# A change to a kernel

A Trainium2 kernel in Tile for eight cores. Each change is traced through the code before it is run; then its result is given, and at the end why.

## The inputs

From the reference program:

~~~python
kernel_name = 'mk_xattn_ffn_d1_seqx_r4_634ee4'
~~~

The reference program's inputs, by name, type and shape, before any split over the cores:

~~~text
x: bfloat16 [16, 128, 1024]
ctx_4096: bfloat16 [16, 128, 1024]
L0_xattn_Wq_d: bfloat16 [1024, 128]
L0_xattn_W_qk: bfloat16 [128, 1024]
L0_xattn_Wkv_d: bfloat16 [1024, 64]
L0_xattn_Wv_u: bfloat16 [64, 1024]
L0_ffn_route_w: bfloat16 [8, 1024]
L0_ffn_A: bfloat16 [8, 16, 1024]
L0_ffn_Bw: bfloat16 [8, 1024, 16]
~~~

## The kernel

This version passes the check below.

~~~python
import concourse.tile as tile
from concourse import mybir, bass, masks
from concourse.libnrt import (
    PhysicalAddress,
    TRN2_NUM_CORES_PER_NODE as NODE,
    get_dma_mask_from_physical,
    logical_to_physical_core_id,
)
BF = mybir.dt.bfloat16
F32 = mybir.dt.float32
F32R = mybir.dt.float32r
U32 = mybir.dt.uint32
AF = mybir.ActivationFunctionType
ALU = mybir.AluOpType
AX = mybir.AxisListType
ENG = mybir.EngineType
ALL = ("core_a", "core_b", "hbm")
E = 1024
EPS = 1e-5
MU, NW = 136, 266
SCHEDULE = """
ident G
tx1A P 0
st0A V
tx0A P 1
st1A V
agA V
tc1A P 2
srmA G
bmA P 3
tc0A P 4
cs P 5
veA V
ex1A S
ex0A V
pwA G
wd G
ec1A S
ncs V
ec0A V
brA P 6
bmsA S
st1B S
cqA P 7
tA V
ckA P 0
cqTA V
st0B S
q0A P 1
q1A P 2
ckTA V
tx0B P 3
ssaB G
eq0A V
tx1B P 5
eq1A S
ex0B V
ex1B V
vA P 4 7
ssbB G
s0A P 6 0
ev1A S
pt P 1
ev0A S
z0A P 3 2
m00A V
m01A V
mnB P 5
tc0B P 7
srmB V
n00A P
veB V
s1A P 6 4
wm S
tc1B P 1
pwB G
bmB P 0
ec0B S
n01A P
cqB P 5
x00A S
m10A V
brB P 7
z1A P 3 6
m11A V
bmsB S
tB V
n10A P
a00A P 0
x01A S
cqTB V
ec1B S
r00A V
pb G
x10A S
a01A P 2
r01A V
u00A V
u01A V
n11A P
q0B P 4
wall N
a10A P 5
x11A S
eq0B S
ckB P 1
ckTB S
r10A V
a11A P 7
q1B P 3
y01A V
u10A V
y00A G
r11A V
s0B P 0 6
y10A G
eq1B S
ws P 2
yt0A P 4
u11A V
m01B V
s1B P 1 5
m00B V
w0A S
m10B V
y11A G
z0B P 7 3
ey0A S
yt1A P 6
w1A S
n00B P
sscA G
ey1A V
x00B S
h0A P 0
vB P 4 1
h1A P
ews S
m11B V
ev0B S
lgA V
n01B P
ssdA G
vfA V
x01B S
mxA V
z1B P 6 7
n10B P
rvA V
a00B P 2
miA V
rs0A P 5
rs1A P 4
gmA V
gA V
r00B V
whA V
x10B S
a01B P 0
wtA P 3
u00B V
r01B V
ev1B S
n11B P
ewtA V
a10B P 6
y00B V
u01B V
x11B S
r10B V
f1A P
f0A P
a11B P 2
o1A V
r11B V
y01B V
yt0B P 1
u11B V
o0A S
u10B V
y11B V
w0B S
ey0B S
y10B V
w1B S
yt1B P 3
sscB G
ey1B V
h0B P 0
ssdB G
h1B P
lgB V
rs1B P 7
rs0B P 4
vfB V
mxB V
rvB V
miB V
gmB V
gB V
whB V
wtB P 5
ewtB V
f0B P
o0B V
f1B P
o1B S
"""
def input_shard_spec():
    return {
        "x": (ALL, None, None),
        "ctx_4096": (ALL, None, None),
        "L0_ffn_route_w": (None, ALL),
        "L0_ffn_A": (None, None, ALL),
        "L0_ffn_Bw": (None, ALL, None),
    }
def phys(lg, parity):
    return logical_to_physical_core_id(lg, parity, trn_type="TRN2")
def flat(ap):
    return ap.rearrange("p a b -> p (a b)")
def kernel(tc, ins, outs):
    nc = tc.nc
    out = outs[0]
    x, ctx = ins["x"], ins["ctx_4096"]
    V, S, G, T = nc.vector, nc.scalar, nc.gpsimd, nc.tensor
    def copy(eng, dst, src):
        if eng == "S":
            S.copy(dst, src)
        else:
            {"V": V, "G": G}[eng].tensor_copy(dst, src)
    with tc.sbuf_pool(name="sb", bufs=1) as sb, tc.psum_pool(name="ps", bufs=1) as pp:
        def tl(name, shape, dt=F32):
            return sb.tile(list(shape), dt, name=name)
        xs = [tl(f"x{b}", [128, 1024], BF) for b in range(2)]
        cs = [tl(f"c{b}", [128, 1024], BF) for b in range(2)]
        wq = tl("wq", [128, 8, 128], BF)
        wkv = tl("wkv", [128, 8, 64], BF)
        wqk = tl("wqk", [128, 1024], BF)
        wv = tl("wv", [128, 512], BF)
        a_in = tl("a_in", [128, 128], BF)
        r_in = tl("r_in", [8, 128], BF)
        b_in = tl("b_in", [128, 8, 16], BF)
        wq_src = ins["L0_xattn_Wq_d"].rearrange("(h p c) l -> p h c l", h=2, c=4)
        wkv_src = ins["L0_xattn_Wkv_d"].rearrange("(h p c) l -> p h c l", h=2, c=4)
        ld = nc.sync.dma_start
        for h in range(2):
            ld(out=xs[0][:, 512 * h : 512 * h + 512], in_=x[0, :, 512 * h : 512 * h + 512])
        for h in range(2):
            ld(out=cs[0][:, 512 * h : 512 * h + 512], in_=ctx[0, :, 512 * h : 512 * h + 512])
        ld(out=wq[:].rearrange("p (h c) l -> p h (c l)", h=2), in_=wq_src.rearrange("p h c l -> p h (c l)"))
        ld(out=wkv[:].rearrange("p (h c) l -> p h (c l)", h=2), in_=wkv_src.rearrange("p h c l -> p h (c l)"))
        ld(out=wqk[:], in_=ins["L0_xattn_W_qk"][:, :])
        ld(out=xs[1][:], in_=x[1])
        ld(out=wv[0:64, :], in_=ins["L0_xattn_Wv_u"][:, 0:512])
        ld(out=wv[64:128, :], in_=ins["L0_xattn_Wv_u"][:, 512:1024])
        ld(out=r_in[:], in_=ins["L0_ffn_route_w"][:, :])
        ld(out=a_in[:], in_=ins["L0_ffn_A"].rearrange("e r d -> (e r) d"))
        ld(out=b_in[:], in_=ins["L0_ffn_Bw"].rearrange("e o r -> o e r"))
        ld(out=cs[1][:], in_=ctx[1])
        ident = tl("ident", [128, 128], BF)
        identr = tl("identr", [128, 128], F32R)
        ones = tl("ones", [128, 512], BF)
        pm = tl("pm", [128, 2], BF)
        half = tl("half", [128, 1])
        iota8 = tl("iota8", [128, 8], U32)
        warm = tl("warm", [128, 1])
        wkv2 = tl("wkv2", [128, 8, 2, 64], BF)
        ncs = tl("ncs", [128, 1])
        wmine = tl("wmine", [128, NW], BF)
        wall = tl("wall", [128, 8, NW], BF)
        wsm = tl("wsm", [128, 136])
        vt = [tl(f"vt{b}", [128, 16, 65], BF) for b in range(2)]
        recv = [[tl(f"recv{b}{h}", [128, 8, 512], BF) for h in range(2)] for b in range(2)]
        outt = [[tl(f"outt{b}{h}", [128, 512], BF) for h in range(2)] for b in range(2)]
        coll = tc.collective(
            replica_groups=[list(range(8))],
            shared_outs=[wall[:], *[recv[b][h][:] for b in range(2) for h in range(2)]],
            sems=5,
        )
        with coll as cc:
            class Stages:
                def __init__(s, b):
                    s.b = b
                    s.n = 0
                    t = lambda name, shape, dt=F32: tl(f"{name}{b}", shape, dt)
                    s.xT, s.cT, s.qT, s.yT = (t(n, [128, 8, 128], BF) for n in ("xT", "cT", "qT", "yT"))
                    s.stats, s.mv = t("stats", [128, 12]), t("mv", [128, 2])
                    s.sq, s.ss, s.ve, s.rs = t("sq", [128, 2]), t("ss", [128, 2]), t("ve", [128, 1]), t("rs", [128, 1], F32R)
                    s.mean = t("mean", [128, 1], F32R)
                    s.mb, s.t1 = t("mb", [128, 128]), t("tt", [128, 128])
                    s.cqT, s.ckT = t("cqT", [128, 128], BF), t("ckT", [128, 128], BF)
                    s.y1 = t("y1", [128, 1024], BF)
                    s.sq2, s.ss2, s.ve2, s.rv = t("sqb", [128, 2]), t("ssb", [128, 2]), t("veb", [128, 1]), t("rv", [128, 1])
                    s.t2, s.m8, s.i8, s.g = t("t2", [128, 136]), t("m8", [128, 8]), t("i8", [128, 8], U32), t("g", [128, 8])
                    s.gm, s.wh, s.whT = t("gm", [128, 1]), t("wh", [128, 8, 16], BF), t("whT", [128, 128], BF)
                    s.nm = {k: t("nm" + k, [128, 4], BF) for k in ("00", "01", "10", "11")}
                    s.ex = {k: t("ex" + k, [128, 4, 128], BF) for k in s.nm}
                    s.rc = {k: t("rc" + k, [128, 4, 1]) for k in s.nm}
                    s.un = {k: t("un" + k, [128, 4, 64], BF) for k in s.nm}
                    s.p = {}
                def bank(s, key, k, shape=(128, 512), dt=F32):
                    s.p[key] = pp.tile(list(shape), dt, name=f"p{key}_{s.b}", tag=f"bank{k}")
                    return s.p[key]
                def do_ident(s, e, bk):
                    pass
                do_wall = do_ident
                def do_cs(s, e, bk):
                    p = s.bank("cs", bk[0])
                    for c in range(8):
                        T.matmul(p[:, 0:1], lhsT=wq[:, c, :], rhs=ones[:, 0:1], start=c == 0, stop=c == 7)
                def do_ncs(s, e, bk):
                    V.tensor_scalar(out=ncs[:], in0=s.p["cs"][:, 0:1], scalar1=-1.0, scalar2=None, op0=ALU.mult)
                def do_wd(s, e, bk):
                    G.tensor_copy(wkv2[:], wkv[:].unsqueeze(2).to_broadcast([128, 8, 2, 64]))
                def do_pt(s, e, bk):
                    p = s.bank("pt", bk[0], (128, 264), BF)
                    T.transpose(p[:, 0:8], r_in[:], ident[0:8, 0:8])
                    T.transpose(p[:, 8:136], a_in[:], ident[:])
                    T.transpose(p[:, 136:264], flat(b_in[:]), ident[:])
                def do_wm(s, e, bk):
                    copy(e, wmine[:, 0:136], s.p["pt"][:, 0:136])
                    copy(e, wmine[:, 138:NW], s.p["pt"][:, 136:264])
                def do_pb(s, e, bk):
                    inc = cc.remote_dma_broadcast_einops(wall[:], wmine[:], remote_sem=cc.sems[4], repeat="R p f -> S p R f")
                    cc.wait_inc(cc.sems[4], inc, acquire=[wall[:]])
                def do_ws(s, e, bk):
                    p = s.bank("ws", bk[0])
                    for c in range(8):
                        T.matmul(p[:, 0:136], lhsT=ones[:, 0:128], rhs=wall[:, c, 0:136], start=c == 0, stop=c == 7)
                def do_ews(s, e, bk):
                    copy(e, wsm[:], s.p["ws"][:, 0:136])
                def trans(s, key, src, h, bk):
                    p = s.bank(key, bk[0], (128, 512), BF)
                    for c in range(4):
                        T.transpose(p[:, c * 128 : (c + 1) * 128], src[:, 512 * h + c : 512 * h + 512 : 4], ident[:])
                def do_tx(s, e, bk, h):
                    s.trans(f"tx{h}", xs[s.b], h, bk)
                def do_ex(s, e, bk, h):
                    copy(e, flat(s.xT[:, 4 * h : 4 * h + 4, :]), s.p[f"tx{h}"][:])
                def do_tc(s, e, bk, h):
                    s.trans(f"tc{h}", cs[s.b], h, bk)
                def do_ec(s, e, bk, h):
                    copy(e, flat(s.cT[:, 4 * h : 4 * h + 4, :]), s.p[f"tc{h}"][:])
                def do_st(s, e, bk, h):
                    src = xs[s.b][:, 512 * h : 512 * h + 512]
                    if e == "V":
                        V.bn_stats(out=s.stats[:, 6 * h : 6 * h + 6], in_=src)
                    else:
                        junk = tl(f"junk{s.b}{h}", [128, 512], BF)
                        S.activation(junk[:], src, AF.Square, accum_out=s.sq[:, h : h + 1])
                def do_ag(s, e, bk):
                    V.bn_aggr(out=s.mv[:], in_=s.stats[:])
                def sums(s, ss, sq, stage):
                    if stage == 0:
                        G.tensor_tensor(out=ss[:, 0:1], in0=sq[:, 0:1], in1=sq[:, 1:2], op=ALU.add)
                    else:
                        G.tensor_scalar(out=ss[:, 1:2], in0=ss[:, 0:1], scalar1=1.0 / E, scalar2=EPS, op0=ALU.mult, op1=ALU.add)
                def do_ssa(s, e, bk):
                    s.sums(s.ss, s.sq, 0)
                def do_ssb(s, e, bk):
                    s.sums(s.ss, s.sq, 1)
                def do_mn(s, e, bk):
                    p = s.bank("mn", bk[0])
                    for c in range(8):
                        T.matmul(p[:, 0:2], lhsT=s.xT[:, c, :], rhs=pm[:], start=c == 0, stop=c == 7)
                def do_srm(s, e, bk):
                    copy(e, s.mean[:], s.mv[:, 0:1] if s.b == 0 else s.p["mn"][:, 0:1])
                def var(s, dst, ss, p):
                    V.scalar_tensor_tensor(out=dst[:], in0=p[:, 1:2], scalar=p[:, 0:1], in1=ss[:, 1:2], op0=ALU.mult, op1=ALU.add)
                def do_ve(s, e, bk):
                    if s.b == 0:
                        V.tensor_scalar(out=s.ve[:], in0=s.mv[:, 1:2], scalar1=EPS, scalar2=None, op0=ALU.add)
                    else:
                        s.var(s.ve, s.ss, s.p["mn"])
                def do_pw(s, e, bk):
                    G.tensor_tensor(out=s.rs[:], in0=s.ve[:], in1=half[:], op=ALU.pow)
                def spread(s, key, col, bk):
                    p = s.bank(key, bk[0])
                    T.matmul(p[:, 0:128], lhsT=col[:].to_broadcast([128, 128]), rhs=identr[:], start=True, stop=True)
                def do_bm(s, e, bk):
                    s.spread("bm", s.mean, bk)
                def do_bms(s, e, bk):
                    copy(e, s.mb[:], s.p["bm"][:, 0:128])
                def do_br(s, e, bk):
                    s.spread("br", s.rs, bk)
                def do_cq(s, e, bk):
                    p = s.bank("cq", bk[0])
                    for c in range(8):
                        T.matmul(p[:, 0:128], lhsT=wq[:, c, :], rhs=s.xT[:, c, :], start=c == 0, stop=c == 7)
                def do_t(s, e, bk):
                    V.scalar_tensor_tensor(out=s.t1[:], in0=s.mb[:], scalar=ncs[:], in1=s.p["cq"][:, 0:128], op0=ALU.mult, op1=ALU.add)
                def do_cqT(s, e, bk):
                    V.tensor_tensor(out=s.cqT[:], in0=s.t1[:], in1=s.p["br"][:, 0:128], op=ALU.mult)
                def do_q(s, e, bk, h):
                    p = s.bank(f"q{h}", bk[0])
                    for i in range(4):
                        j = 128 * (4 * h + i)
                        T.matmul(p[:, i * 128 : i * 128 + 128], lhsT=wqk[:, j : j + 128], rhs=s.cqT[:], start=True, stop=True)
                def do_eq(s, e, bk, h):
                    copy(e, flat(s.qT[:, 4 * h : 4 * h + 4, :]), s.p[f"q{h}"][:])
                def do_ck(s, e, bk):
                    p = s.bank("ck", bk[0])
                    for c in range(8):
                        T.matmul(p[:, 0:128], lhsT=wkv2[:, c, :, :].rearrange("p t l -> p (t l)"), rhs=s.cT[:, c, :], start=c == 0, stop=c == 7)
                def do_ckT(s, e, bk):
                    copy(e, s.ckT[:], s.p["ck"][:, 0:128])
                def do_v(s, e, bk):
                    for h in range(2):
                        sl = slice(64 * h, 64 * h + 64)
                        T.matmul(s.bank(f"v{h}", bk[h])[:], lhsT=s.ckT[sl, :], rhs=wv[sl, :], start=True, stop=True)
                def do_ev(s, e, bk, h):
                    copy(e, vt[s.b][:, 8 * h : 8 * h + 8, 0:64], s.p[f"v{h}"][:].rearrange("p (h d) -> p h d", d=64))
                def do_s(s, e, bk, h):
                    ps = [s.bank(f"s{h}{p}", bk[p]) for p in range(2)]
                    for i in range(4):
                        for p in range(2):
                            sl = slice(64 * p, 64 * p + 64)
                            T.matmul(ps[p][:, i * 128 : i * 128 + 128], lhsT=s.qT[sl, 4 * h + i, :], rhs=s.ckT[sl, :], start=True, stop=True)
                def do_z(s, e, bk, h):
                    for p in range(2):
                        sl = slice(64 * p, 64 * p + 64)
                        T.matmul(s.bank(f"z{h}{p}", bk[p])[:], lhsT=s.ckT[sl, :], rhs=flat(s.qT[sl, 4 * h : 4 * h + 4, :]), start=True, stop=False)
                def do_m(s, e, bk, h, p):
                    k = f"{h}{p}"
                    V.tensor_reduce(out=s.nm[k][:], in_=s.p["s" + k][:].rearrange("p (h k) -> p h k", k=128), axis=AX.X, op=ALU.max, negate=True)
                def do_n(s, e, bk, h, p):
                    k = f"{h}{p}"
                    for i in range(4):
                        T.matmul(
                            s.p["z" + k][:, i * 128 : i * 128 + 128],
                            lhsT=s.nm[k][:, i : i + 1].to_broadcast([128, 128]),
                            rhs=ident[:],
                            start=False,
                            stop=i == 3,
                        )
                def do_x(s, e, bk, h, p):
                    k = f"{h}{p}"
                    S.activation(flat(s.ex[k][:]), s.p["z" + k][:], AF.Exp, scale=0.125)
                def do_a(s, e, bk, h, p):
                    k = f"{h}{p}"
                    u = s.bank("u" + k, bk[0], (128, 4, 65))
                    for i in range(4):
                        T.matmul(u[:, i, :], lhsT=s.ex[k][:, i, :], rhs=vt[s.b][:, 2 * (4 * h + i) + p, :], start=True, stop=True)
                def do_r(s, e, bk, h, p):
                    k = f"{h}{p}"
                    V.reciprocal(s.rc[k][:], s.p["u" + k][:, :, 64:65])
                def do_u(s, e, bk, h, p):
                    k = f"{h}{p}"
                    V.tensor_tensor(out=s.un[k][:], in0=s.p["u" + k][:, :, 0:64], in1=s.rc[k][:].to_broadcast([128, 4, 64]), op=ALU.mult)
                def do_y(s, e, bk, h, p):
                    y1v, xv = (a[:].rearrange("p (a t d) -> p a t d", t=2, d=64)[:, 4 * h : 4 * h + 4, p, :] for a in (s.y1, xs[s.b]))
                    {"V": V, "G": G}[e].tensor_tensor(out=y1v, in0=s.un[f"{h}{p}"][:], in1=xv, op=ALU.add)
                def do_w(s, e, bk, h):
                    junk = tl(f"junky{s.b}{h}", [128, 512], BF)
                    S.activation(junk[:], s.y1[:, 512 * h : 512 * h + 512], AF.Square, accum_out=s.sq2[:, h : h + 1])
                def do_ssc(s, e, bk):
                    s.sums(s.ss2, s.sq2, 0)
                def do_ssd(s, e, bk):
                    s.sums(s.ss2, s.sq2, 1)
                def do_yt(s, e, bk, h):
                    p = s.bank(f"yt{h}", bk[0], (128, 512), BF)
                    for c in range(4):
                        o = 512 * h + 128 * c
                        T.transpose(p[:, c * 128 : (c + 1) * 128], s.y1[:, o : o + 128], ident[:])
                def do_ey(s, e, bk, h):
                    copy(e, flat(s.yT[:, 4 * h : 4 * h + 4, :]), s.p[f"yt{h}"][:])
                def do_h(s, e, bk, h):
                    if h == 0:
                        s.bank("h", bk[0])
                    for c in range(4 * h, 4 * h + 4):
                        T.matmul(s.p["h"][:, 0:138], lhsT=s.yT[:, c, :], rhs=wall[:, c, 0:138], start=c == 0, stop=c == 7)
                def do_vf(s, e, bk):
                    s.var(s.ve2, s.ss2, s.p["h"][:, MU : MU + 2])
                def do_rv(s, e, bk):
                    V.reciprocal(s.rv[:], s.ve2[:])
                def do_lg(s, e, bk):
                    p = s.p["h"]
                    V.scalar_tensor_tensor(out=s.t2[:], in0=wsm[:], scalar=p[:, MU + 1 : MU + 2], in1=p[:, 0:136], op0=ALU.mult, op1=ALU.add)
                def do_mx(s, e, bk):
                    V.max(out=s.m8[:], in_=s.t2[:, 0:8])
                def do_mi(s, e, bk):
                    V.max_index(out=s.i8[:], in_max=s.m8[:], in_values=s.t2[:, 0:8])
                def do_gm(s, e, bk):
                    V.tensor_tensor(out=s.gm[:], in0=s.m8[:, 0:1], in1=s.rv[:], op=ALU.mult)
                def do_g(s, e, bk):
                    V.tensor_tensor(out=s.g[:], in0=iota8[:], in1=s.i8[:, 0:1].to_broadcast([128, 8]), op=ALU.is_equal)
                def do_wh(s, e, bk):
                    V.scalar_tensor_tensor(
                        out=s.wh[:],
                        in0=s.t2[:, 8:136].rearrange("p (e r) -> p e r", r=16),
                        scalar=s.gm[:],
                        in1=s.g[:].unsqueeze(2).to_broadcast([128, 8, 16]),
                        op0=ALU.mult,
                        op1=ALU.mult,
                    )
                def do_wt(s, e, bk):
                    T.transpose(s.bank("wt", bk[0], (128, 128), BF)[:], flat(s.wh[:]), ident[:])
                def do_ewt(s, e, bk):
                    copy(e, s.whT[:], s.p["wt"][:])
                def do_rs(s, e, bk, h):
                    T.matmul(s.bank(f"o{h}", bk[0])[:], lhsT=ident[:], rhs=s.y1[:, 512 * h : 512 * h + 512], start=True, stop=False)
                def do_f(s, e, bk, h):
                    T.matmul(s.p[f"o{h}"][:], lhsT=s.whT[:], rhs=wall[:, 4 * h : 4 * h + 4, 138:NW], start=False, stop=True)
                def do_o(s, e, bk, h):
                    copy(e, outt[s.b][h][:], s.p[f"o{h}"][:])
                def do_dm(s, e, bk, n, key="dm"):
                    p = s.bank(f"{key}{s.n}", bk[0])
                    s.n += 1
                    for _ in range(n):
                        T.matmul(p[:], lhsT=ones[:, 0:128], rhs=ones[:], start=True, stop=True)
            A, B = Stages(0), Stages(1)
            masks.make_identity(nc, ident[:])
            V.memset(ones[:], 1.0)
            V.memset(pm[:, 0:1], 1.0 / E)
            V.memset(pm[:, 1:2], -1.0 / E)
            V.memset(half[:], -0.5)
            S.activation(warm[:], half[:], AF.Exp)
            for k in range(8):
                V.memset(iota8[:, k : k + 1], k)
            V.tensor_copy(identr[:], ident[:])
            for b in range(2):
                G.memset(vt[b][:, :, 64:65], 1.0)
            G.memset(wmine[:, MU : MU + 1], 1.0 / E)
            G.memset(wmine[:, MU + 1 : MU + 2], -1.0 / E)
            with tc.manual_schedule(engines={ENG.PE, ENG.DVE, ENG.Activation, ENG.Pool}):
                A.do_dm("P", [7], 5)
                for line in SCHEDULE.split("\n"):
                    w = line.split()
                    if not w:
                        continue
                    name, stage = w[0], A
                    if name[-1] in "AB":
                        name, stage = name[:-1], B if name[-1] == "B" else A
                    digits = [int(ch) for ch in name if ch.isdigit()]
                    getattr(stage, "do_" + name.rstrip("0123456789"))(w[1], [int(k) for k in w[2:]], *digits)
            ov = out.rearrange("(r b) q f -> q r b f", b=2)
            for arm in tc.SwitchCoreId([ENG.Pool, ENG.SP], n=2 * NODE):
                par = arm.node_id_4 & 1
                rank = arm.logical % 8
                lg0 = arm.logical - rank
                root = phys(lg0, par)
                if rank == 0:
                    cc.wait_entry_barrier(synchronizes=[])
                    total = sum(bin(get_dma_mask_from_physical(phys(lg0 + r, par), root)).count("1") for r in range(1, 8))
                    for b in range(2):
                        for h in range(2):
                            fs = slice(512 * h, 512 * h + 512)
                            nc.sync.dma_start(out=ov[:, 0, b, fs], in_=outt[b][h][:])
                        for h in range(2):
                            fs = slice(512 * h, 512 * h + 512)
                            cc.wait_inc(cc.sems[2 * b + h], total, acquire=[recv[b][h][:]])
                            nc.sync.dma_start(out=ov[:, 1:8, b, fs], in_=recv[b][h][:, 1:8, :])
                else:
                    mask = get_dma_mask_from_physical(arm.pa.phys % NODE, root)
                    pa = PhysicalAddress.from_phys(root)
                    for b in range(2):
                        for h in range(2):
                            cc.remote_dma(
                                recv[b][h][:, rank, :],
                                outt[b][h][:],
                                remote_sem=cc.sems[2 * b + h],
                                pid=pa.pnc,
                                routing_id=arm.pa.rid,
                                dma_engine_mask=mask,
                            )
~~~

## The check

Each version is built for the chip and then run in the instruction-level simulator with its race detector on. The run must end, and the outputs must be finite and agree with the reference within bounds. A version can fail by a data race, a semaphore race, a deadlock, NaN or inf, wrong values, a read of memory that it has not written, or a refusal by the build. The simulator fills memory that was never written with NaN and refuses most reads of bytes that still belong to an earlier tile. Tile gives a tile its slot at its first write; tiles of one tag take their slots in the order in which the code first writes them, while other ready work may be reordered; a deadlock over slots is found when the kernel is built.

## Change 1, to the kernel above

~~~diff
--- before.py
+++ after.py
@@ -17,194 +17,194 @@
 ALL = ("core_a", "core_b", "hbm")
 E = 1024
 EPS = 1e-5
-MU, NW = 136, 266
+NW = 264
+MU, NC = 136, 138
 SCHEDULE = """
-ident G
-tx1A P 0
 st0A V
-tx0A P 1
 st1A V
 agA V
+ident G
+tx0A P 0
+srmA G
+tx1A P 1
+ex1A V
+veA V
 tc1A P 2
-srmA G
+pwA G
+ec1A V
 bmA P 3
 tc0A P 4
+ex0A S
+wd G
 cs P 5
-veA V
-ex1A S
-ex0A V
-pwA G
-wd G
-ec1A S
+cqA P 6
+ec0A S
+pt P 7
+brA P 0
+ckA P 1
+bmsA V
 ncs V
-ec0A V
-brA P 6
-bmsA S
+tA V
+cqTA V
+q1A P 2
+ckTA S
+q0A P 3
+eq0A V
+vA P 5 4
+eq1A S
+st0B S
+tx0B P 6
+wm V
+ex0B V
+tx1B P 0
+ex1B V
+ev0A S
+s0A P 1 2
+ev1A S
+z0A P 3 7
 st1B S
-cqA P 7
-tA V
-ckA P 0
-cqTA V
-st0B S
-q0A P 1
-q1A P 2
-ckTA V
-tx0B P 3
-ssaB G
-eq0A V
-tx1B P 5
-eq1A S
-ex0B V
-ex1B V
-vA P 4 7
-ssbB G
-s0A P 6 0
-ev1A S
-pt P 1
-ev0A S
-z0A P 3 2
+tc1B P 6
+s1A P 5 0
+ec1B S
 m00A V
+tc0B P 4
+n00A P
 m01A V
-mnB P 5
-tc0B P 7
+x00A S
+ssbB V
+pb G
+m11A V
+mnB P 1
+n01A P
 srmB V
-n00A P
+x01A S
+z1A P 2 6
 veB V
-s1A P 6 4
-wm S
-tc1B P 1
 pwB G
-bmB P 0
-ec0B S
-n01A P
-cqB P 5
-x00A S
+a00A P 0
 m10A V
-brB P 7
-z1A P 3 6
-m11A V
+bmB P 3
+n11A P
+r00A V
+cqB P 1
 bmsB S
+x11A S
+a01A P 7
+wall N
+ec0B V
+n10A P
+u00A V
+brB P 5
+x10A S
+a11A P 3
+ckB P 4
+y00A G
 tB V
-n10A P
-a00A P 0
-x01A S
+r01A V
 cqTB V
-ec1B S
-r00A V
-pb G
-x10A S
-a01A P 2
-r01A V
-u00A V
+r11A V
 u01A V
-n11A P
-q0B P 4
-wall N
-a10A P 5
-x11A S
+ckTB S
+q0B P 6
+u11A V
+a10A P 0
+ws P 1
+r10A V
+u10A V
+y01A G
+ews V
 eq0B S
-ckB P 1
-ckTB S
-r10A V
-a11A P 7
-q1B P 3
-y01A V
-u10A V
-y00A G
-r11A V
-s0B P 0 6
-y10A G
+s0B P 5 2
+y10A V
+q1B P 7
+w0A S
+yt0A P 4
+m00B V
+y11A G
+wc0 G
 eq1B S
-ws P 2
-yt0A P 4
-u11A V
+ey0A S
+z0B P 3 6
 m01B V
+yt1A P 0
+wc1 G
 s1B P 1 5
-m00B V
-w0A S
-m10B V
-y11A G
-z0B P 7 3
-ey0A S
-yt1A P 6
 w1A S
 n00B P
-sscA G
+x00B S
+vB P 7 2
+h0A P 4
 ey1A V
-x00B S
-h0A P 0
-vB P 4 1
 h1A P
-ews S
+ev0B S
+n01B P
 m11B V
-ev0B S
-lgA V
-n01B P
-ssdA G
+m10B V
+z1B P 0 5
+sscA V
+a00B P 3
+mxA V
 vfA V
-x01B S
-mxA V
-z1B P 6 7
-n10B P
+miA V
 rvA V
-a00B P 2
-miA V
-rs0A P 5
-rs1A P 4
+n11B P
+gA V
+ev1B S
 gmA V
-gA V
+rs1A P 1
 r00B V
 whA V
-x10B S
-a01B P 0
-wtA P 3
 u00B V
+x01B S
+a01B P 7
+wtA P 2
 r01B V
-ev1B S
-n11B P
 ewtA V
-a10B P 6
 y00B V
+n10B P
 u01B V
 x11B S
+a11B P 6
+r11B V
+f0A P 4
+x10B S
+o01A V
+f1A P
+o00A V
+o10A S
+a10B P 3
 r10B V
-f1A P
-f0A P
-a11B P 2
-o1A V
-r11B V
+u11B V
 y01B V
-yt0B P 1
-u11B V
-o0A S
 u10B V
+yt0B P 5
+o11A S
+w0B S
 y11B V
-w0B S
-ey0B S
 y10B V
 w1B S
-yt1B P 3
-sscB G
+ey0B V
+yt1B P 2
 ey1B V
-h0B P 0
-ssdB G
+h0B P 7
+sscB V
+rs1B P 0
 h1B P
-lgB V
-rs1B P 7
-rs0B P 4
+mxB V
 vfB V
-mxB V
+miB V
 rvB V
-miB V
+gB V
 gmB V
-gB V
 whB V
-wtB P 5
+wtB P 4
 ewtB V
-f0B P
-o0B V
+f0B P 1
 f1B P
-o1B S
+o00B V
+o10B S
+o11B S
+o01B V
 """
 def input_shard_spec():
     return {
@@ -249,13 +249,13 @@
             ld(out=cs[0][:, 512 * h : 512 * h + 512], in_=ctx[0, :, 512 * h : 512 * h + 512])
         ld(out=wq[:].rearrange("p (h c) l -> p h (c l)", h=2), in_=wq_src.rearrange("p h c l -> p h (c l)"))
         ld(out=wkv[:].rearrange("p (h c) l -> p h (c l)", h=2), in_=wkv_src.rearrange("p h c l -> p h (c l)"))
-        ld(out=wqk[:], in_=ins["L0_xattn_W_qk"][:, :])
-        ld(out=xs[1][:], in_=x[1])
-        ld(out=wv[0:64, :], in_=ins["L0_xattn_Wv_u"][:, 0:512])
-        ld(out=wv[64:128, :], in_=ins["L0_xattn_Wv_u"][:, 512:1024])
         ld(out=r_in[:], in_=ins["L0_ffn_route_w"][:, :])
         ld(out=a_in[:], in_=ins["L0_ffn_A"].rearrange("e r d -> (e r) d"))
         ld(out=b_in[:], in_=ins["L0_ffn_Bw"].rearrange("e o r -> o e r"))
+        ld(out=wqk[:], in_=ins["L0_xattn_W_qk"][:, :])
+        ld(out=wv[0:64, :], in_=ins["L0_xattn_Wv_u"][:, 0:512])
+        ld(out=wv[64:128, :], in_=ins["L0_xattn_Wv_u"][:, 512:1024])
+        ld(out=xs[1][:], in_=x[1])
         ld(out=cs[1][:], in_=ctx[1])
         ident = tl("ident", [128, 128], BF)
         identr = tl("identr", [128, 128], F32R)
@@ -268,14 +268,16 @@
         ncs = tl("ncs", [128, 1])
         wmine = tl("wmine", [128, NW], BF)
         wall = tl("wall", [128, 8, NW], BF)
-        wsm = tl("wsm", [128, 136])
+        wcen = tl("wcen", [128, 8, NC], BF)
+        mean1 = tl("mean1", [128, 128], BF)
+        wsm = tl("wsm", [128, MU])
         vt = [tl(f"vt{b}", [128, 16, 65], BF) for b in range(2)]
-        recv = [[tl(f"recv{b}{h}", [128, 8, 512], BF) for h in range(2)] for b in range(2)]
-        outt = [[tl(f"outt{b}{h}", [128, 512], BF) for h in range(2)] for b in range(2)]
+        recv = [[tl(f"recv{b}{h}", [128, 8, 256], BF) for h in range(4)] for b in range(2)]
+        outt = [[tl(f"outt{b}{h}", [128, 256], BF) for h in range(4)] for b in range(2)]
         coll = tc.collective(
             replica_groups=[list(range(8))],
-            shared_outs=[wall[:], *[recv[b][h][:] for b in range(2) for h in range(2)]],
-            sems=5,
+            shared_outs=[wall[:], *[recv[b][h][:] for b in range(2) for h in range(4)]],
+            sems=9,
         )
         with coll as cc:
             class Stages:
@@ -285,13 +287,13 @@
                     t = lambda name, shape, dt=F32: tl(f"{name}{b}", shape, dt)
                     s.xT, s.cT, s.qT, s.yT = (t(n, [128, 8, 128], BF) for n in ("xT", "cT", "qT", "yT"))
                     s.stats, s.mv = t("stats", [128, 12]), t("mv", [128, 2])
-                    s.sq, s.ss, s.ve, s.rs = t("sq", [128, 2]), t("ss", [128, 2]), t("ve", [128, 1]), t("rs", [128, 1], F32R)
+                    s.sq, s.ss, s.ve, s.rs = t("sq", [128, 2]), t("ss", [128, 1]), t("ve", [128, 1]), t("rs", [128, 1], F32R)
                     s.mean = t("mean", [128, 1], F32R)
                     s.mb, s.t1 = t("mb", [128, 128]), t("tt", [128, 128])
                     s.cqT, s.ckT = t("cqT", [128, 128], BF), t("ckT", [128, 128], BF)
                     s.y1 = t("y1", [128, 1024], BF)
-                    s.sq2, s.ss2, s.ve2, s.rv = t("sqb", [128, 2]), t("ssb", [128, 2]), t("veb", [128, 1]), t("rv", [128, 1])
-                    s.t2, s.m8, s.i8, s.g = t("t2", [128, 136]), t("m8", [128, 8]), t("i8", [128, 8], U32), t("g", [128, 8])
+                    s.sq2, s.ss2, s.ve2, s.rv = t("sqb", [128, 2]), t("ssb", [128, 1]), t("veb", [128, 1]), t("rv", [128, 1])
+                    s.m8, s.i8, s.g = t("m8", [128, 8]), t("i8", [128, 8], U32), t("g", [128, 8])
                     s.gm, s.wh, s.whT = t("gm", [128, 1]), t("wh", [128, 8, 16], BF), t("whT", [128, 128], BF)
                     s.nm = {k: t("nm" + k, [128, 4], BF) for k in ("00", "01", "10", "11")}
                     s.ex = {k: t("ex" + k, [128, 4, 128], BF) for k in s.nm}
@@ -318,17 +320,19 @@
                     T.transpose(p[:, 8:136], a_in[:], ident[:])
                     T.transpose(p[:, 136:264], flat(b_in[:]), ident[:])
                 def do_wm(s, e, bk):
-                    copy(e, wmine[:, 0:136], s.p["pt"][:, 0:136])
-                    copy(e, wmine[:, 138:NW], s.p["pt"][:, 136:264])
+                    copy(e, wmine[:], s.p["pt"][:])
                 def do_pb(s, e, bk):
-                    inc = cc.remote_dma_broadcast_einops(wall[:], wmine[:], remote_sem=cc.sems[4], repeat="R p f -> S p R f")
-                    cc.wait_inc(cc.sems[4], inc, acquire=[wall[:]])
+                    inc = cc.remote_dma_broadcast_einops(wall[:], wmine[:], remote_sem=cc.sems[8], repeat="R p f -> S p R f")
+                    cc.wait_inc(cc.sems[8], inc, acquire=[wall[:]])
                 def do_ws(s, e, bk):
                     p = s.bank("ws", bk[0])
                     for c in range(8):
-                        T.matmul(p[:, 0:136], lhsT=ones[:, 0:128], rhs=wall[:, c, 0:136], start=c == 0, stop=c == 7)
+                        T.matmul(p[:, 0:136], lhsT=mean1[:], rhs=wall[:, c, 0:136], start=c == 0, stop=c == 7)
                 def do_ews(s, e, bk):
                     copy(e, wsm[:], s.p["ws"][:, 0:136])
+                def do_wc(s, e, bk, h):
+                    cs_ = slice(4 * h, 4 * h + 4)
+                    G.tensor_tensor(out=wcen[:, cs_, 0:MU], in0=wall[:, cs_, 0:MU], in1=wsm[:].unsqueeze(1).to_broadcast([128, 4, MU]), op=ALU.subtract)
                 def trans(s, key, src, h, bk):
                     p = s.bank(key, bk[0], (128, 512), BF)
                     for c in range(4):
@@ -347,18 +351,13 @@
                         V.bn_stats(out=s.stats[:, 6 * h : 6 * h + 6], in_=src)
                     else:
                         junk = tl(f"junk{s.b}{h}", [128, 512], BF)
-                        S.activation(junk[:], src, AF.Square, accum_out=s.sq[:, h : h + 1])
+                        S.activation(junk[:], src, AF.Square, scale=1.0 / 32, accum_out=s.sq[:, h : h + 1])
                 def do_ag(s, e, bk):
                     V.bn_aggr(out=s.mv[:], in_=s.stats[:])
-                def sums(s, ss, sq, stage):
-                    if stage == 0:
-                        G.tensor_tensor(out=ss[:, 0:1], in0=sq[:, 0:1], in1=sq[:, 1:2], op=ALU.add)
-                    else:
-                        G.tensor_scalar(out=ss[:, 1:2], in0=ss[:, 0:1], scalar1=1.0 / E, scalar2=EPS, op0=ALU.mult, op1=ALU.add)
-                def do_ssa(s, e, bk):
-                    s.sums(s.ss, s.sq, 0)
+                def sums(s, ss, sq):
+                    V.scalar_tensor_tensor(out=ss[:], in0=sq[:, 0:1], scalar=EPS, in1=sq[:, 1:2], op0=ALU.add, op1=ALU.add)
                 def do_ssb(s, e, bk):
-                    s.sums(s.ss, s.sq, 1)
+                    s.sums(s.ss, s.sq)
                 def do_mn(s, e, bk):
                     p = s.bank("mn", bk[0])
                     for c in range(8):
@@ -366,7 +365,7 @@
                 def do_srm(s, e, bk):
                     copy(e, s.mean[:], s.mv[:, 0:1] if s.b == 0 else s.p["mn"][:, 0:1])
                 def var(s, dst, ss, p):
-                    V.scalar_tensor_tensor(out=dst[:], in0=p[:, 1:2], scalar=p[:, 0:1], in1=ss[:, 1:2], op0=ALU.mult, op1=ALU.add)
+                    V.scalar_tensor_tensor(out=dst[:], in0=p[:, 1:2], scalar=p[:, 0:1], in1=ss[:], op0=ALU.mult, op1=ALU.add)
                 def do_ve(s, e, bk):
                     if s.b == 0:
                         V.tensor_scalar(out=s.ve[:], in0=s.mv[:, 1:2], scalar1=EPS, scalar2=None, op0=ALU.add)
@@ -452,11 +451,9 @@
                     {"V": V, "G": G}[e].tensor_tensor(out=y1v, in0=s.un[f"{h}{p}"][:], in1=xv, op=ALU.add)
                 def do_w(s, e, bk, h):
                     junk = tl(f"junky{s.b}{h}", [128, 512], BF)
-                    S.activation(junk[:], s.y1[:, 512 * h : 512 * h + 512], AF.Square, accum_out=s.sq2[:, h : h + 1])
+                    S.activation(junk[:], s.y1[:, 512 * h : 512 * h + 512], AF.Square, scale=1.0 / 32, accum_out=s.sq2[:, h : h + 1])
                 def do_ssc(s, e, bk):
-                    s.sums(s.ss2, s.sq2, 0)
-                def do_ssd(s, e, bk):
-                    s.sums(s.ss2, s.sq2, 1)
+                    s.sums(s.ss2, s.sq2)
                 def do_yt(s, e, bk, h):
                     p = s.bank(f"yt{h}", bk[0], (128, 512), BF)
                     for c in range(4):
@@ -468,18 +465,15 @@
                     if h == 0:
                         s.bank("h", bk[0])
                     for c in range(4 * h, 4 * h + 4):
-                        T.matmul(s.p["h"][:, 0:138], lhsT=s.yT[:, c, :], rhs=wall[:, c, 0:138], start=c == 0, stop=c == 7)
+                        T.matmul(s.p["h"][:, 0:NC], lhsT=s.yT[:, c, :], rhs=wcen[:, c, :], start=c == 0, stop=c == 7)
                 def do_vf(s, e, bk):
                     s.var(s.ve2, s.ss2, s.p["h"][:, MU : MU + 2])
                 def do_rv(s, e, bk):
                     V.reciprocal(s.rv[:], s.ve2[:])
-                def do_lg(s, e, bk):
-                    p = s.p["h"]
-                    V.scalar_tensor_tensor(out=s.t2[:], in0=wsm[:], scalar=p[:, MU + 1 : MU + 2], in1=p[:, 0:136], op0=ALU.mult, op1=ALU.add)
                 def do_mx(s, e, bk):
-                    V.max(out=s.m8[:], in_=s.t2[:, 0:8])
+                    V.max(out=s.m8[:], in_=s.p["h"][:, 0:8])
                 def do_mi(s, e, bk):
-                    V.max_index(out=s.i8[:], in_max=s.m8[:], in_values=s.t2[:, 0:8])
+                    V.max_index(out=s.i8[:], in_max=s.m8[:], in_values=s.p["h"][:, 0:8])
                 def do_gm(s, e, bk):
                     V.tensor_tensor(out=s.gm[:], in0=s.m8[:, 0:1], in1=s.rv[:], op=ALU.mult)
                 def do_g(s, e, bk):
@@ -487,7 +481,7 @@
                 def do_wh(s, e, bk):
                     V.scalar_tensor_tensor(
                         out=s.wh[:],
-                        in0=s.t2[:, 8:136].rearrange("p (e r) -> p e r", r=16),
+                        in0=s.p["h"][:, 8:136].rearrange("p (e r) -> p e r", r=16),
                         scalar=s.gm[:],
                         in1=s.g[:].unsqueeze(2).to_broadcast([128, 8, 16]),
                         op0=ALU.mult,
@@ -500,14 +494,20 @@
                 def do_rs(s, e, bk, h):
                     T.matmul(s.bank(f"o{h}", bk[0])[:], lhsT=ident[:], rhs=s.y1[:, 512 * h : 512 * h + 512], start=True, stop=False)
                 def do_f(s, e, bk, h):
-                    T.matmul(s.p[f"o{h}"][:], lhsT=s.whT[:], rhs=wall[:, 4 * h : 4 * h + 4, 138:NW], start=False, stop=True)
-                def do_o(s, e, bk, h):
-                    copy(e, outt[s.b][h][:], s.p[f"o{h}"][:])
-                def do_dm(s, e, bk, n, key="dm"):
-                    p = s.bank(f"{key}{s.n}", bk[0])
+                    if h == 0:
+                        s.bank("o0", bk[0])
+                    T.matmul(s.p[f"o{h}"][:], lhsT=s.whT[:], rhs=wall[:, 4 * h : 4 * h + 4, 136:NW], start=h == 0, stop=True)
+                def do_o(s, e, bk, h, k):
+                    dst, src = outt[s.b][2 * h + k][:], s.p[f"o{h}"][:, 256 * k : 256 * k + 256]
+                    if h == 0:
+                        V.tensor_tensor(out=dst, in0=src, in1=s.y1[:, 256 * k : 256 * k + 256], op=ALU.add)
+                    else:
+                        S.copy(dst, src)
+                def do_dm(s, e, bk, cols):
+                    p = s.bank(f"dm{s.n}", bk[0])
                     s.n += 1
-                    for _ in range(n):
-                        T.matmul(p[:], lhsT=ones[:, 0:128], rhs=ones[:], start=True, stop=True)
+                    for n in cols:
+                        T.matmul(p[:, 0:n], lhsT=ones[:, 0:128], rhs=ones[:, 0:n], start=True, stop=True)
             A, B = Stages(0), Stages(1)
             masks.make_identity(nc, ident[:])
             V.memset(ones[:], 1.0)
@@ -520,10 +520,11 @@
             V.tensor_copy(identr[:], ident[:])
             for b in range(2):
                 G.memset(vt[b][:, :, 64:65], 1.0)
-            G.memset(wmine[:, MU : MU + 1], 1.0 / E)
-            G.memset(wmine[:, MU + 1 : MU + 2], -1.0 / E)
+            G.memset(wcen[:, :, MU : MU + 1], 1.0 / E)
+            G.memset(wcen[:, :, MU + 1 : MU + 2], -1.0 / E)
+            G.memset(mean1[:], 1.0 / E)
             with tc.manual_schedule(engines={ENG.PE, ENG.DVE, ENG.Activation, ENG.Pool}):
-                A.do_dm("P", [7], 5)
+                A.do_dm("P", [7], [512, 512, 512, 256])
                 for line in SCHEDULE.split("\n"):
                     w = line.split()
                     if not w:
@@ -543,22 +544,22 @@
                     cc.wait_entry_barrier(synchronizes=[])
                     total = sum(bin(get_dma_mask_from_physical(phys(lg0 + r, par), root)).count("1") for r in range(1, 8))
                     for b in range(2):
-                        for h in range(2):
-                            fs = slice(512 * h, 512 * h + 512)
+                        for h in (2, 0, 3, 1):
+                            fs = slice(256 * h, 256 * h + 256)
                             nc.sync.dma_start(out=ov[:, 0, b, fs], in_=outt[b][h][:])
-                        for h in range(2):
-                            fs = slice(512 * h, 512 * h + 512)
-                            cc.wait_inc(cc.sems[2 * b + h], total, acquire=[recv[b][h][:]])
+                        for h in (2, 0, 3, 1):
+                            fs = slice(256 * h, 256 * h + 256)
+                            cc.wait_inc(cc.sems[4 * b + h], total, acquire=[recv[b][h][:]])
                             nc.sync.dma_start(out=ov[:, 1:8, b, fs], in_=recv[b][h][:, 1:8, :])
                 else:
                     mask = get_dma_mask_from_physical(arm.pa.phys % NODE, root)
                     pa = PhysicalAddress.from_phys(root)
                     for b in range(2):
-                        for h in range(2):
+                        for h in (2, 0, 3, 1):
                             cc.remote_dma(
                                 recv[b][h][:, rank, :],
                                 outt[b][h][:],
-                                remote_sem=cc.sems[2 * b + h],
+                                remote_sem=cc.sems[4 * b + h],
                                 pid=pa.pnc,
                                 routing_id=arm.pa.rid,
                                 dma_engine_mask=mask,
~~~

### Trace

1. Hunks in diff order.
- Constants: `NW` 266→264, new `NC` 138. `SCHEDULE` is rewritten: new banks, plus `wc0`, `wc1`, `o00..o11`; `lg`, `rs0`, `ssa`, `ssd` are gone.
- Loads: `r_in`, `a_in`, `b_in` move earlier.
- Tiles: `wcen` [128,8,138], `mean1`, `recv`/`outt` as 4×256 per batch, `sems=9`. `ss`/`ss2` have one column; `t2` is gone.
- `do_wm` is one copy. `do_pb` uses sem 8. `do_ws` uses `mean1`. `do_wc` is new on Pool.
- Squares are scaled by 1/32; `sums` is one DVE op; `var` reads `ss[:]`.
- `do_h` reads `wcen`; `mx`, `mi`, `wh` read PSUM; `do_f`, `do_o`, `do_dm` change.
- Memsets now target `wcen` and `mean1`. The tail loops over (2,0,3,1) with sems `4*b+h`.

2. Packed weights. `pt` writes columns 0:8, 8:136 and 136:264, all of [128,264]. `copy(e, wmine[:], s.p["pt"][:])` therefore writes every byte of `wmine`. Does anything still expect the old columns 136:138? `do_ws` reads 0:136, `do_wc` reads 0:136, and `do_f` reads `136:NW` = 128 columns for four ranks, 512 in all. The layouts agree.

3. Mean subtraction. `mean1` is 1/1024, exact in bf16. Eight matmuls over `wall[:, c, 0:136]` give each column's mean over 1024 rows, repeated on all partitions. `wc0` writes `wcen[:,0:4,0:136]` and `wc1` writes `[:,4:8,0:136]`; the memsets write 136 and 137 for all eight c. `h0A` reads c 0..3 and `h1A` reads 4..7, after `wc0` and `wc1` in the text. The result is yW − (sum y)(mean W), the same as the old −mu·colsum term. Rounding of `wcen` to bf16 adds error near that of the already bf16 `y1`. Could it flip a near-tie in routing? The added noise is of the size the kernel already carries, so the risk is small but not zero.

4. Variance. `Square` with scale 1/32 gives x²/1024; the DVE op gives sq0 + EPS + sq1. `var` adds (−mu)(mu). `ssbB` follows `st0B` and `st1B`; `sscA` follows `w0A`, `w1A`; `sscB` follows `w0B`, `w1B`. Values and orders hold.

5. DVE operands in PSUM. `V.max` reads `h[:,0:8]` (one PSUM input). `max_index` takes `m8` in SBUF and values in PSUM. `wh` has PSUM `in0`, SBUF `g`. `do_o` h=0 has PSUM and SBUF `y1`. `var` has one PSUM tensor plus a PSUM pointer scalar, which the Trainium skill's PSUM page does not count in its limit of one tensor input. `do_wc` on Pool touches `wall`, `wsm`, `wcen`, all SBUF; `srmA G` reads `mv` in SBUF, while `srmB` reads PSUM and is on V. All are legal.

6. Bank slots: does each tile's last reader stand before the next first write of that bank?
- Bank 0: tx0A/ex0A, brA/cqTA, tx1B/ex1B, s11A/m11A, a00A/u00A, a10A/u10A, yt1A/ey1A, z10B/x10B, rs1B. Each reader is earlier.
- Bank 1: tx1A/ex1A, ckA/ckTA, s00A/m00A, mnB/veB, cqB/tB, ws/ews, s10B/m10B, rs1A/o11A, f0B.
- Bank 2: tc1A/ec1A, q1A/eq1A, s01A/m01A, z10A/x10A, s01B/m01B, v1B/ev1B, wtA/ewtA, yt1B.
- Bank 3: bmA/bmsA, q0A/eq0A, z00A/x00A, bmB/bmsB, a11A/u11A, z00B/x00B, a00B/u00B, a10B.
- Bank 4: tc0A/ec0A, v1A/ev1A, tc0B/ec0B, ckB/ckTB, yt0A/ey0A, hA/whA, f0A/o00A, wtB.
- Bank 5: cs/ncs, v0A/ev0A, s10A/m10A, brB/cqTB, s00B/m00B, s11B/m11B, z11B/x11B, yt0B.
- Bank 6: cqA/tA, tx0B/ex0B, tc1B/ec1B, z11A/x11A, q0B/eq0B, z01B/x01B, a11B.
- Bank 7: dm, pt/wm, z01A/x01A, a01A/u01A, q1B/eq1B, v0B/ev0B, a01B/u01B, hB.
Every pair is in text order, so engine queues and slot releases all point backward; no cycle forms.

7. Producers before consumers in the new order. `cqA` follows `ex1A` and `ex0A`; `ckA` follows `wd`, `ec1A`, `ec0A`; `brA` follows `pwA`. `cqB` precedes `ec0B`, but it reads `xT`, not `cT`; `ckB` comes after `ec0B`. `a00B` precedes `ev1B`: its heads are 0, 2, 4, 6, all written by `ev0B`; `a11B` comes after `ev1B`. `yt0A` follows `y00A` and `y01A`; `yt1A` follows `y10A` and `y11A`. `ews` precedes `wc0`. None is read early.

8. Accumulation. `f0` now starts bank 4 (A) or 1 (B) itself with `start=h == 0`; `o1` keeps `rs1` start=True then `f1` start=False. Is the residual lost for half 0? `do_o` adds `y1[:, 256k:256k+256]` on DVE, so it appears once in each half. In banks 1 and 0 no other matmul falls between `rs1` and `f1`. The `z` groups open over whole banks and their `n` matmuls are undisturbed.

9. Bank collisions. Halves of `o0` are both read on V, halves of `o1` both on S, so two engines never read one of those banks together. Sharing within a tile is otherwise serialised through dependencies.

10. Pool wait. `pb` broadcasts, then waits on sem 8. It now stands before `pwB`. For its data the broadcast needs only `pt` and `wm`; no core needs a later Pool result to send, so all eight broadcasts leave and every wait ends. `ws` and `wc` read `wall` after the acquire.

11. Tail. `o` index 2h+k covers 0..3 and `fs` covers 256 columns each. Sems `4*b+h` are 0..7, distinct, and 8 belongs to `wall`. Each of seven senders sends one DMA per (b,h), so `total`, the sum of mask counts, still matches. Sender order and receiver order are both (2,0,3,1), and `outt[2]` is filled whatever the rank. `recv` slots 1..7 are written; slot 0 is not read. `shared_outs` lists all eight `recv` tiles.

12. Space: `recv` and `outt` totals are unchanged; `wcen` adds 2208 bytes and `mean1` 256, while both `t2` go.

13. Forecast. No certain fault was met. The riskiest new access is `do_h` reading `wcen`, assembled by Pool memsets and two Pool subtractions; `G wc0`/`wc1` before `h0A`/`h1A` and full column cover close it. What remains is the small routing-precision risk of step 3. The version should pass.

Verdict before the run: it passes the check (chance of passing: 86 in 100).

### Result

The version deadlocked.

~~~text
concourse.bass_interp.DeadlockException: Deadlock detected!
Tile mean1_212 (needed by I-439, InstTensorCopy from kernel.py::230) is waiting for a slot of tag 'mean1' (without tag= or offset=, a tile's tag is its name) of pool 'sb' (bufs=1); all of that tag's slots are held by mean1_137.
If the tiles on a line above must be live at the same time, raise bufs= for their tag or give some of them another tag.
Core 0, ins I-445, InstTensorScalarPtr from kernel.py::368 deadlocked waiting for instruction I-439, InstTensorCopy from kernel.py::230 to start in instruction I-445
Core 0, ins I-446, InstTensorTensor from kernel.py::375 deadlocked waiting for instruction I-445, InstTensorScalarPtr from kernel.py::368 to complete in instruction I-446
Core 0, ins I-452, InstTensorReduce from kernel.py::424 deadlocked waiting for instruction I-445, InstTensorScalarPtr from kernel.py::368 to start in instruction I-452
Core 0, ins I-454, InstMatmult from kernel.py::378 deadlocked waiting for instruction I-439, InstTensorCopy from kernel.py::230 to complete in instruction I-454
Core 0, ins I-455, InstMatmult from kernel.py::428 deadlocked waiting for instruction I-454, InstMatmult from kernel.py::378 to start in instruction I-455
Core 0, ins I-456, InstMatmult from kernel.py::428 deadlocked waiting for instruction I-455, InstMatmult from kernel.py::428 to start in instruction I-456
Core 0, ins I-457, InstMatmult from kernel.py::428 deadlocked waiting for instruction I-455, InstMatmult from kernel.py::428 to start in instruction I-457
Core 0, ins I-458, InstMatmult from kernel.py::428 deadlocked waiting for instruction I-457, InstMatmult from
~~~

## Trying a fix

The message says that tile mean1_212, needed by I-439, waits for the only slot of tag 'mean1', held by mean1_137. Two tiles bear that name. The change adds `mean1 = tl("mean1", [128, 128], BF)`; `Stages(1)` builds `s.mean` with `t("mean", ...)`, whose `f"{name}{b}"` also gives mean1. The memset of the new tile takes the slot first, and it is free only after `ws`, which reads it as `lhsT=mean1[:]`. But `ws` stands on PE behind `bmB`, which reads what `srmB` writes, and `srmB` is the first write of stage B's tile. So I-439 waits for `ws`, and `ws` for I-439. The message is cut at I-458. Both tiles are live together, so the new constant needs its own tag; renaming it there leaves the stage names regular. No other printed tile name repeats.

~~~diff
--- before.py
+++ after.py
@@ -270,5 +270,5 @@
         wall = tl("wall", [128, 8, NW], BF)
         wcen = tl("wcen", [128, 8, NC], BF)
-        mean1 = tl("mean1", [128, 128], BF)
+        mean1 = tl("meanw", [128, 128], BF)
         wsm = tl("wsm", [128, MU])
         vt = [tl(f"vt{b}", [128, 16, 65], BF) for b in range(2)]
~~~

With the name meanw the constant has a slot of its own, so `srmB` can write stage B's mean while `ws` still lies ahead, and the cycle is gone. No instruction or order changes. The extra slot is small beside the two `t2` tiles that went. The deadlock came at build time, so a second fault in values, in races or in the rounding of `wcen` near a routing tie could still show; the traced bank order makes another slot cycle unlikely. Chance of passing: 88 in 100.

The patched version passed the check.

The run confirms that the deadlock came from the shared tag alone and that nothing else in change 1 fails the check; the patched version was not run on a chip. The patch cures the fault: it alters one name string, adds no ordering and gives up no part of the change. The shared slot already had the 256 bytes per partition of the larger tile, so the patch adds only a small slot for stage B's mean, which holds 4 bytes per partition. Renaming the stage tile in `s.mean = t("mean", [128, 1], F32R)` would have been another place to mend.

## Why change 1 failed

The rule comes from the message: without `tag=` or `offset=`, a tile's tag is its name, and pool `sb` has `bufs=1`, so two tiles of one name share one slot even when they are different Python objects of different shapes. Before the change only stage B's mean bore that name, and `ws` read `ones`, so no slot of `sb` tied `srmB` to `ws`.

On a chip. The build stops while the instructions are being ordered, so no program exists and nothing reaches a chip.

The trace in hindsight. No step tested the new name against the names already in pool `sb`. Step 12 counted `mean1` as 256 bytes of mere growth, and step 3 treated it as a separate buffer. Step 6 concluded "no cycle forms" after checking only the PSUM tags `bank0` to `bank7`; the SBUF pool also has `bufs=1`, and its tags went unchecked. Expanding `f"{name}{b}"` for both stages, then reading `srmB`, `bmB`, `ws` in `SCHEDULE`, was enough to find the cycle before the run. The patched version keeps that order, which is harmless once the tags differ.

Step 7's producer checks followed Python objects, which are distinct even when their slot is not. Step 10 also spoke of Pool waiting on semaphore 8; by default `cc.wait_inc` executes nothing, and later accesses to `wall` on this core wait. That slip did not affect the outcome.

To carry over. When a change adds a named tile to a `bufs=1` pool whose tags default to names, expand every generated name such as `f"{name}{b}"` and compare. If two match, check that the first tile's last use can run before the second's first write.
